# A change to a kernel

A Trainium2 kernel in raw Bass for eight cores. Each change is traced through the code before it is run; then its result is given, and at the end why.

## The inputs

From the reference program:

~~~python
kernel_name = 'mk_macaron_d1_jaxref_r8_722041'
_drawn_inputs = setup_inputs
def setup_inputs(seed: int=0):
    np.random.seed(seed)
    _w = jnp.asarray
    def _L0_attn_setup():
        import jax, jax.numpy as jnp
        import numpy as np
        import math
        B, T, C = (4, 256, 128)
        H, DQK, DV = (16, 64, 64)
        key = jax.random.key(seed)
        k1, k2, k3, k4, k5 = jax.random.split(key, 5)
        x_q = jax.random.normal(k1, (B, T, C), dtype=jnp.float32)
        w_q = jax.random.normal(k2, (H, DQK, C), dtype=jnp.float32) / math.sqrt(C)
        w_k = jax.random.normal(k3, (H, DQK, C), dtype=jnp.float32) / math.sqrt(C)
        w_v = jax.random.normal(k4, (H, DV, C), dtype=jnp.float32) / math.sqrt(C)
        w_o = jax.random.normal(k5, (DV * H, C), dtype=jnp.float32) / math.sqrt(C)
        return {'x_q': x_q, 'w_q': w_q, 'w_k': w_k, 'w_v': w_v, 'w_o': w_o}
    _L0_attn_in = _L0_attn_setup()
    def _L0_ffn_setup():
        import jax, jax.numpy as jnp
        import numpy as np
        DIM = 128
        def _reference_tuple_inner(x, W_r, W_k, W_v, mu_r, mu_k):
            B, T, C = x.shape
            x_prev = jnp.concatenate([jnp.zeros((B, 1, C), x.dtype), x[:, :-1, :]], axis=1)
            xr = mu_r * x + (1.0 - mu_r) * x_prev
            xk = mu_k * x + (1.0 - mu_k) * x_prev
            r = jax.nn.sigmoid(jnp.einsum('btc,dc->btd', xr, W_r))
            k = jnp.einsum('btc,dc->btd', xk, W_k)
            k_act = jnp.square(jax.nn.relu(k))
            out = r * jnp.einsum('btc,dc->btd', k_act, W_v)
            new_state = x[:, -1, :]
            return (out, new_state)
        key = jax.random.key(seed)
        ks = jax.random.split(key, 6)
        B, T, C = (8, 256, DIM)
        x = jax.random.normal(ks[0], (B, T, C), dtype=jnp.float32)
        s = 1.0 / np.sqrt(C)
        W_r = jax.random.uniform(ks[1], (C, C), jnp.float32, -s, s)
        W_k = jax.random.uniform(ks[2], (C, C), jnp.float32, -s, s)
        W_v = jax.random.uniform(ks[3], (C, C), jnp.float32, -s, s)
        mu_r = jax.random.uniform(ks[4], (C,), jnp.float32)
        mu_k = jax.random.uniform(ks[5], (C,), jnp.float32)
        return {'x': x, 'W_r': W_r, 'W_k': W_k, 'W_v': W_v, 'mu_r': mu_r, 'mu_k': mu_k}
    _L0_ffn_in = _L0_ffn_setup()
    _d = {'L0_attn_x_q': _L0_attn_in['x_q'], 'L0_attn_w_q': _L0_attn_in['w_q'], 'L0_attn_w_k': _L0_attn_in['w_k'], 'L0_attn_w_v': _L0_attn_in['w_v'], 'L0_attn_w_o': _L0_attn_in['w_o'], 'L0_ffn_W_r': _L0_ffn_in['W_r'], 'L0_ffn_W_k': _L0_ffn_in['W_k'], 'L0_ffn_W_v': _L0_ffn_in['W_v'], 'L0_ffn_mu_r': _L0_ffn_in['mu_r'], 'L0_ffn_mu_k': _L0_ffn_in['mu_k']}
    _x0 = _d['L0_attn_x_q']
    _d['L0_attn_x_q'] = jax.random.normal(jax.random.fold_in(jax.random.key(seed), 1), (1, 2048, 128), dtype=_x0.dtype)
    del _x0
    return _d
def setup_inputs(seed=0):
    import zlib
    import numpy as np
    out = dict(_drawn_inputs(seed))
    spreads = {}
    factors = {'L0_ffn_W_r': 3.316, 'L0_ffn_mu_r': 6.571}
    for name, (base, spread) in spreads.items():
        noise = np.random.default_rng([zlib.crc32(name.encode()), seed]).standard_normal(out[name].shape)
        drawn = base * np.exp(spread * noise) if base else spread * noise
        out[name] = jnp.asarray(drawn.astype(out[name].dtype))
    for name, factor in factors.items():
        out[name] = (out[name] * factor).astype(out[name].dtype)
    return out
~~~

## The kernel

This version passes the check below. Parts that the changes do not touch are left out, as marked.

~~~python
import numpy as np
import concourse.bass as bass
import concourse.mybir as mybir
from contextlib import ExitStack
C = 128
T = 2048
CORES = 8
H = 16
D = 64
PAIRS = H // 2
TB = 128
NB = T // TB
OWN = TB // CORES
LEAD = TB - OWN
OE = OWN + 1
CH = 512
RUN = H * OWN
NG = NB // 2
GC = 2 * RUN
HR = NB // 2
# ... lines 21 to 26 left out
TINY = 1e-30
NP = 4
NE = 3
NS = 3
Z_BANK, MX_BANKS, F_BANKS = 3, (4, 5), (6, 7)
Z_EXT_BANK = 7
WARM_BANK = Z_BANK
MW = C + 1
POOL_SHARE = 3 / 8
EXT = "ext"
HH = H // 2
GROUPS = [(r, r + 2, 0, H) for r in range(0, NB - 4, 2)]
GROUPS += [EXT, (NB - 4, NB, 0, HH), (NB - 4, NB, HH, H)]
EXT_AT = GROUPS.index(EXT)
def group_runs(g):
    return (0, NB) if g == EXT else g[:2]
def run_width(g):
    return H if g == EXT else (g[3] - g[2]) * OWN
def group_width(g):
    return run_width(g) * (group_runs(g)[1] - group_runs(g)[0])
def group_units(m):
    r0, r1 = group_runs(GROUPS[m])
    w = run_width(GROUPS[m])
    return [(m, j, max(0, j - r0) * w, w if j >= r0 else 0) for j in range(r1)]
UNITS = []
# ... lines 52 to 59 left out
def pool_from(u):
    m, _, off, _ = UNITS[u]
    width = group_width(GROUPS[m])
# ... lines 63 to 68 left out
PIECES = [(m, t, k // CH, k, min(CH, n - k), edge) for m, g in enumerate(GROUPS)
# ... lines 70 to 73 left out
KEY_BLOCKS = [(0, 4), (4, 8), (8, 12), (12, 16)]
KEY_JOBS = range(len(KEY_BLOCKS))
# ... lines 76 to 78 left out
END_JOBS = (len(KEY_BLOCKS), len(KEY_BLOCKS) + 1)
JOBS = len(KEY_BLOCKS) + 2
Q_BLOCKS = [(0, 4), (4, 8), (8, 16)]
Q_USES = [(b0, b1, range(h, min(H, h + CH // (OE * (b1 - b0))))) for b0, b1 in Q_BLOCKS
          for h in range(0, H, CH // (OE * (b1 - b0)))]
# ... lines 84 to 153 stand in the diff
    ("pool", "diff"): MIXED, ("dve", "mix"): MIXED,
    ("act", "scale"): ACT_SCALED, ("dve", "shift"): ACT_SCALED,
    ("dve", "scale.a"): [job for job in range(JOBS) if job not in ACT_SCALED],
    ("dve", "edge"): [u for u, unit in enumerate(UNITS) if unit[3] > 0],
# ... lines 158 to 167 left out
def wait(eng, sem, n):
    if n > 0:
        eng.wait_ge(sem, n)
def macaron_kernel(nc, x_slab, w_ffn, mu, w_qk, w_vo, table, y):
# ... lines 172 to 174 left out
    with ctx:
        def sb(name, shape, dt=F32):
            return ctx.enter_context(nc.sbuf_tensor(name, shape, dt))
        def sem(name):
            return ctx.enter_context(nc.semaphore(name))
        xk = sb("xk", [128, NB, C])
        xo = sb("xo", [128, 2, C])
        xe = sb("xe", [NB, C])
# ... lines 183 to 192 left out
        qh, ql = sb("qh", [C, NB * RUN], F32R), sb("ql", [C, NB * RUN], F32R)
        e_parts = sb("e_parts", [C, 2, NB * H], F32R)
        eh, el = e_parts[:, 0, :], e_parts[:, 1, :]
        mrow = sb("mrow", [4, 2, TB], F32R)
# ... lines 197 to 204 stand in the diff
        gated = sb("gated", [128, CH])
        wf = sb("wf", [C, 3, C])
        wmix = sb("wmix", [C, 2, 2, C])
        mus = sb("mus", [C, 2])
        omu = sb("omu", [C, 2])
        wqk = sb("wqk", [128, 2, PAIRS, C])
# ... lines 211 to 216 stand in the diff
        bn = sb("bn", [128, 2, JOBS, 4, 6])
        mv = sb("mv", [128, 2, JOBS, 4, 2])
        ve = sb("ve", [128, 2, JOBS, 4])
        rs = sb("rs", [128, 2, JOBS, 4])
        nmr = sb("nmr", [128, len(KEY_JOBS), 4])
# ... lines 222 to 233 stand in the diff
        mask_k = sb("mask_k", [128, RUN])
        mask_ke = sb("mask_ke", [128, H])
        warm = sb("warm", [128, 1])
        warm_in = sb("warm_in", [128, CH], BF16)
        ps = ctx.enter_context(nc.psum_tensor("ps", [128, 8, CH], F32))
        d_wf, d_mu, d_qk, d_vo, d_tab, d_out = (
            sem(n) for n in ("d_wf", "d_mu", "d_qk", "d_vo", "d_tab", "d_out"))
# ... lines 241 to 246 stand in the diff
            sem("s_" + n) for n in ("valid", "col", "xhp", "unit", "edge", "masked", "ze", "z_low", "z_first"))
        s_bn = {k: sem("s_bn" + k) for k in "ab"}
        s_mv = {k: sem("s_mv" + k) for k in "ab"}
        s_ve = {k: sem("s_ve" + k) for k in "ab"}
        s_rs = {k: sem("s_rs" + k) for k in "ab"}
        s_xn = {k: sem("s_xn" + k) for k in "ab"}
        s_xna = sem("s_xnact")
        s_nmr = sem("s_nmr")
        s_t1, s_xT, s_df, s_xm, s_k, s_relu, s_ka, s_r, s_gate, s_v, s_g, s_x1, s_t2, s_hi, s_lo, s_vh, s_vl = (
            sem("s_" + n) for n in ("t1", "xT", "df", "xm", "k", "relu", "ka", "r", "gate", "v", "g", "x1", "t2",
                                    "hi", "lo", "vh", "vl"))
# ... lines 258 to 265 stand in the diff
            if job in KEY_JOBS:
                b0, b1 = KEY_BLOCKS[job]
                if kind == "a":
                    return [(xk[:, b, :], xn[:, job % 2, b - b0, :]) for b in range(b0, b1)]
# ... lines 270 to 284 left out
        def keys_job(block):
            return next(job for job, (_, b1) in enumerate(KEY_BLOCKS) if block < b1)
        def ffn_bank(step, job):
            banks = {0: (0, 1, 2, 3, 0), 1: (4, 5, 6, 7, 4), END_JOBS[1]: (2, 3, 6, 7, 0)}
            return banks.get(job, (6, 7, 6, 7, 6))[("T1", "K", "R", "V", "T2").index(step)]
        def fold_banks(kind, n):
            return ((4, 5), (6, 7))[n] if kind == "G" else F_BANKS
# ... lines 292 to 311 stand in the diff
                return [parts[:, :].rearrange("c (r q) -> c r q", q=H) for parts in (eh, el)]
            return [parts[:, :].rearrange("c (r q) -> c r q", q=RUN)[:, g[0]:g[1], g[2] * OWN:g[3] * OWN]
                    for parts in (qh, ql)]
        def tile_columns(m, tile):
# ... lines 316 to 318 left out
            run, part = divmod(tile, (g[3] - g[2]) // HH)
# ... lines 320 to 327 left out
        def q_parts(main, ext, n):
            b0, b1, heads = Q_USES[n]
# ... lines 330 to 332 left out
            to = main[:, b0 * RUN:b1 * RUN].rearrange("c (r h p) -> c h r p", h=H, p=OWN)[:, hs, :, :]
# ... lines 334 to 340 left out
        def _(sp):
            def slab(job):
                b0, b1 = KEY_BLOCKS[job]
                sp.dma_start(xk[:, b0:b1, :], x_slab[:, b0:b1, :]).then_inc(d_x[job], 16)
            for step, n in program_of("sp"):
                if step == "slab":
                    slab(n)
                elif step == "mus":
                    sp.dma_start(mus[:, :], mu).then_inc(d_mu, 16)
                elif step == "wf":
                    sp.dma_start(wf[:, :, :], w_ffn).then_inc(d_wf, 16)
                elif step == "tab":
                    sp.dma_start(tab[:, :], table).then_inc(d_tab, 16)
                elif step == "wqk":
                    sp.dma_start(wqk[:, :, :, :], w_qk).then_inc(d_qk, 16)
                elif step == "wvo":
                    sp.dma_start(wvo[:, :, :, :], w_vo).then_inc(d_vo, 16)
                elif step == "own":
                    sp.wait_ge(s_x1, n + 1)
                    b0, b1 = KEY_BLOCKS[n]
                    for b in range(b0, b1):
# ... lines 362 to 367 stand in the diff
                    row = columns(n)[0][0:1, :, :]
                    if run_width(GROUPS[n]) != TB:
                        row = (eh[0:1, :] if GROUPS[n] == EXT else qh[0:1, GROUPS[n][0] * RUN:GROUPS[n][1] * RUN])\
                            .rearrange("o (r t) -> o r t", t=TB)
                    sp.dma_start(row.bitcast(F32), mrow[0:tiles, n % 2, :].bitcast(F32)).then_inc(d_row[n], 16)
                else:
                    sp.wait_ge(s_x1, END_JOBS[n] + 1)
                    sp.dma_start(y[n], xo[:, n, :]).then_inc(d_out, 16)
            sp.wait_ge(d_out, 32)
        @block.tensor
        def _(pe):
            readers = {}
            def take(bank, done, n):
                if bank in readers:
                    pe.wait_ge(*readers[bank])
                readers[bank] = (done, n)
                return ps[:, bank, :]
            for step, n in program_of("pe"):
# ... lines 386 to 393 left out
                elif step == "T1":
                    bank = take(ffn_bank("T1", n), s_xT, n + 1)
                    pe.wait_ge(*scaled("a", n))
                    for i, (_, tile) in enumerate(tiles_of("a", n)):
                        rows = tile.shape[0]
                        mm = pe.transpose(bank[:, i * TB:i * TB + rows], tile, ident[0:rows, 0:rows])
                    mm.then_inc(s_t1, 1)
                elif step in ("K", "R"):
                    bank = take(ffn_bank(step, n), s_relu if step == "K" else s_gate, n + 1)
                    w = 0 if step == "R" else 1
                    width = job_width(n)
# ... lines 405 to 481 left out
                elif step == "scores":
# ... lines 483 to 490 left out
                    width = group_width(GROUPS[m])
                    high, low = [part[:, off // run_width(GROUPS[m]):, :] for part in columns(m)]
                    to = by_run(bank[:, off:width], m)
# ... lines 494 to 496 left out
                    pe.matmul(to, xh[:, keys], low, start=False, stop=True).then_inc(s_sc, 1)
                elif step == "av":
# ... lines 499 to 501 left out
                    pe.wait_ge(s_vl, keys_job(j) + 1)
                    pe.wait_ge(s_ex, n + 1)
                    width = group_width(GROUPS[m])
                    to = ps[:, z_bank(m), off:width]
                    if GROUPS[m] == EXT:
                        pe.wait_ge(s_pd, n + 1)
                        pe.wait_ge(s_pp, n + 1)
                        both = ps[:, z_bank(m), :].rearrange("c (two q) -> c two q", two=2)[:, :, off:width]
                        pe.matmul(both, vh[:, j, :], p_parts[:, :, n % NP, off:width], start=n == FIRST[m], stop=False)
                        pe.matmul(to, vl[:, j, :], ph[:, n % NP, off:width], start=False, stop=n == LAST[m])\
                            .then_inc(s_av, 1)
                        continue
                    pe.matmul(to, vh[:, j, :], ph[:, n % NP, off:width], start=n == FIRST[m], stop=False)
                    pe.matmul(to, vl[:, j, :], ph[:, n % NP, off:width], start=False, stop=False)
                    pe.wait_ge(s_pd, n + 1)
                    pe.wait_ge(s_pp, n + 1)
# ... lines 518 to 536 stand in the diff
            act.activation(warm[:, :], minus_half[:, 0:1], ACT.Exp)
            for step, *rest in program_of("act"):
                n = rest[-1]
                if step == "scale":
                    act.wait_ge(s_nmr, ACT_SCALED.index(n) + 1)
                    wait(act, s_t1, n - 1)
# ... lines 543 to 545 left out
                elif step == "xT":
# ... lines 547 to 552 left out
                    else:
                        half = n - END_JOBS[0]
# ... lines 555 to 562 left out
                elif step == "relu":
                    width = job_width(n)
# ... lines 565 to 571 left out
                elif step == "tanh":
                    width = job_width(n)
# ... lines 574 to 577 left out
                elif step == "T2":
# ... lines 579 to 582 left out
                    first = max(0, min(b1 * TB, CH) - b0 * TB)
# ... lines 584 to 600 left out
                elif step in ("G", "M"):
                    act.wait_ge(s_G if step == "G" else s_M, n + 1)
                    for low, bank in enumerate(fold_banks(step, n)):
                        heads = fold_heads(n, low)
# ... lines 605 to 612 left out
                elif step == "row":
# ... lines 614 to 618 left out
                    to, frm = (qh[0:1, 0:GC], bank[0:1, :]) if n == 0 else \
                        (mrow[0:tiles, n % 2, :], bank[0:tiles, 0:TB])
                    act.activation(to, frm, ACT.Copy).then_inc(s_row, 1)
                elif step == "exp":
                    m, j, off, edge = UNITS[n]
                    act.wait_ge(s_sc, n + 1)
                    if edge:
                        act.wait_ge(s_masked, UNITS_EDGE[n])
                    wait(act, s_av, n - NP + 1)
                    bank = ps[:, n % NS, off:group_width(GROUPS[m])]
                    wait(act, s_pd, n - NE + 1)
                    wait(act, s_pp, n - NE + 1)
                    whole, tile = [(slice(None), n % ring, slice(off, group_width(GROUPS[m]))) for ring in (NE, NP)]
                    act.activation(prob[whole], bank, ACT.Exp, scale=SCALE)
                    act.activation(ph[tile], bank, ACT.Exp, scale=SCALE).then_inc(s_ex, 1)
                elif step == "z":
# ... lines 635 to 654 stand in the diff
            for step, *rest in program_of("dve"):
                n = rest[-1]
                if step == "stats":
                    kind = rest[0]
                    k = "ab".index(kind)
                    if kind == "b":
# ... lines 661 to 668 stand in the diff
                        mm = dve.bn_stats(bn[0:src.shape[0], k, n, i, :], src)
                    mm.then_inc(s_bn[kind], 1)
                    dve.wait_ge(s_bn[kind], n + 1)
                    for i in range(len(tiles)):
                        rows = tiles[i][0].shape[0]
                        mm = dve.bn_aggr(mv[0:rows, k, n, i, :], bn[0:rows, k, n, i, :])
                    mm.then_inc(s_mv[kind], 1)
                elif step == "scale":
# ... lines 677 to 679 left out
                    if kind == "a":
                        wait(dve, s_t1, n - 1)
                    for i, (src, to) in enumerate(tiles_of(kind, n)):
                        rows = src.shape[0]
# ... lines 684 to 690 left out
                elif step == "valid":
                    dve.wait_ge(d_tab, 16)
                    dve.tensor_copy(xv[:, 0, 0:1], tab[:, 0:1]).then_inc(s_valid, 1)
# ... lines 694 to 702 left out
                elif step == "update":
# ... lines 704 to 706 left out
                    width = job_width(n)
# ... lines 708 to 731 left out
                    dve.tensor_tensor(xl[:, at], ps[:, ffn_bank("T2", n), 0:job_width(n)], xh[:, at].bitcast(F32),
                                      ALU.subtract).then_inc(s_lo, 1)
# ... lines 734 to 738 left out
                elif step == "piece":
                    m, tile, part, k0, keys, edge = PIECES[n]
                    dve.wait_ge(s_mx, n + 1)
                    if edge < k0 + keys:
                        dve.wait_ge(s_mask, 2 if GROUPS[m] == EXT else 1)
                        start = max(edge, k0)
                        mask = (mask_e if GROUPS[m] == EXT else mask_q)[:, start - edge:k0 + keys - edge]
                        own = ps[:, mx_bank((step, n)), start - k0:keys]
                        dve.tensor_tensor(own, own, mask, ALU.add).then_inc(s_edge, 1)
                        dve.wait_ge(s_edge, PIECES_EDGE[n])
                    wait(dve, s_neg, m - 1)
                    dve.tensor_reduce(most[:, m % 2, tile, part:part + 1], ps[:, mx_bank((step, n)), 0:keys],
                                      AX.X, ALU.max).then_inc(s_rd, 1)
                elif step == "neg":
                    dve.wait_ge(s_rd, PIECES_TO[n] + 1)
                    wait(dve, s_rowt, n - 1)
# ... lines 755 to 760 left out
                elif step == "edge":
                    m, _, off, edge = UNITS[n]
                    dve.wait_ge(s_sc, n + 1)
                    dve.wait_ge(s_maskp, 1)
                    own = ps[:, n % NS, off:off + edge]
                    mask = mask_ke[:, :] if GROUPS[m] == EXT else mask_k[:, 0:edge]
# ... lines 767 to 773 stand in the diff
                    m, _, off, _ = UNITS[n]
                    dve.wait_ge(s_ex, n + 1)
# ... lines 776 to 811 stand in the diff
            pool.memset(ident[:, :], 0.0).then_inc(s_set, 1)
            pool.memset(minus_half[:, :], -0.5).then_inc(s_set, 1)
            pool.memset(xkT[:, 0:1], 0.0).then_inc(s_set, 1)
            pool.memset(xv[:, 1:, 0:1], 1.0).then_inc(s_set, 1)
            pool.memset(fo[:, :, C:MW], 0.0).then_inc(s_set, 1)
# ... lines 817 to 819 left out
            pool.memset(fo[0:1, :, C:MW], 1.0).then_inc(s_set, 1)
            for step, *rest in program_of("pool"):
# ... lines 822 to 842 left out
                elif step == "less":
                    if n < 2:
                        pool.wait_ge(d_qk, 16)
                        to, frm, column = (wqd, wkd)[n][:, :, :], wqk[:, n, :, :], wqk[:, n, :, 0:1]
                    else:
                        pool.wait_ge(d_vo, 16)
                        pool.tensor_copy(col_v[:, :], wvo[:, 0, :, 0]).then_inc(s_col, 1)
                        pool.wait_ge(s_col, 1)
                        to = frm = wvo[:, 0, :, :]
                        column = col_v[:, :, None]
                    pool.tensor_tensor(to, frm, column.to_broadcast([128, PAIRS, C]), ALU.subtract).then_inc(s_diff, 1)
                elif step == "masks":
# ... lines 855 to 861 left out
                    pool.affine_select(out=mask_k[:, :], in_=mask_k[:, :], compare_op=ALU.is_ge, fill=FARTHER,
                                       base=LEAD, pattern=[[0, H], [1, OWN]], channel_multiplier=-1)\
                        .then_inc(s_maskp, 1)
                elif step == "unit":
# ... lines 866 to 871 stand in the diff
                    pool.tensor_tensor(vl[:, b0:b1, :], xv[:, b0:b1, :], vh[:, b0:b1, :].bitcast(F32), ALU.subtract)\
                        .then_inc(s_vl, 1)
                elif step == "low_p":
                    m, _, off, _ = UNITS[n]
                    pool.wait_ge(s_ex, n + 1)
                    whole, tile = [(slice(None), n % ring, slice(pool_from(n), group_width(GROUPS[m])))
                                   for ring in (NE, NP)]
                    pool.tensor_tensor(pl[tile], prob[whole], ph[tile].bitcast(F32), ALU.subtract).then_inc(s_pp, 1)
def kernel(**inputs):
# ... lines 881 to 895 left out
    part = np.arange(128)
    maps = []
    for core in range(CORES):
        pads = LEAD - OWN * core
        slab = padded[OWN * core:OWN * core + T]
# ... lines 901 to 913 left out
~~~

## The check

Each version is built for the chip and then run in the instruction-level simulator with its race detector on. The run must end, and the outputs must be finite and agree with the reference within bounds. A version can fail by a data race, a semaphore race, a deadlock, NaN or inf, wrong values, a read of memory that it has not written, or a refusal by the build. The simulator fills memory that was never written with NaN and refuses most reads of bytes that still belong to an earlier tile.

## Change 1, to the kernel above

~~~diff
--- before.py
+++ after.py
@@ -84,70 +84,74 @@
 FOLDS = 2
 OP_HEADS = [range(0, 3), range(3, 6), range(6, 8), range(8, 10), range(10, 13), range(13, 16)]
 OP_USES = len(OP_HEADS)
-LAST_TILE_START = 3 * OP_USES - sum(heads[0] >= HH for heads in OP_HEADS)
-OP_TILES = (0, 2, 1)
+LAST_START = OP_USES - sum(heads[0] >= HH for heads in OP_HEADS)
+EARLY = HR * OWN + NB
+EARLY_GROUPS = [m for m, g in enumerate(GROUPS) if g == EXT or g[1] <= HR]
+EARLY_HEADS = [range(h, h + 4) for h in range(0, H, 4)]
+EARLY_BANK, BACK_BANK = 6, 7
 PROGRAMS = {
     "pe": """
-        warm warm warm T1 K R V T1 K R V T1 G G T2 T1 K Q R V T2 Q Q Q piece piece Q piece piece piece Q
-        T2 K piece piece R piece V row piece piece M row scores piece scores piece M piece scores piece
-        scores piece scores T2 piece av piece av piece scores Q row Q av piece piece av Q piece scores Q
-        piece av piece scores Q Q piece av scores scores scores row scores piece piece av av piece piece
-        av scores piece scores piece av piece av piece scores piece scores piece av piece scores piece
-        scores piece av piece scores row av piece av piece av scores piece scores piece scores av piece
-        piece scores av piece piece av av piece scores scores piece scores piece av row av av piece
-        scores piece av scores piece av piece scores scores av scores piece av av piece scores piece av
-        row scores piece scores piece av piece scores av piece scores piece av piece av piece oproj
-        piece scores piece scores piece av piece av piece scores scores piece piece scores av av row
-        piece av scores av av piece scores scores scores av piece scores av piece scores scores av piece
-        av av scores av scores av piece scores piece scores av scores av scores piece scores av scores
-        av piece piece av scores scores av piece av piece scores piece av av scores av scores av scores
-        scores scores av av piece piece scores scores av av scores scores piece av av scores scores av
-        av row scores av av scores scores scores av av av av av scores scores oproj scores av oproj
-        scores scores oproj oproj scores scores oproj oproj av av av oproj av scores oproj scores oproj
-        scores av oproj av av scores av oproj scores av scores oproj scores scores av oproj scores av av
-        av av av av oproj oproj oproj T1 oproj R K V T1 K R V
+        warm warm T1 K R V T1 R K G T1 V T2 G Q T1 K R T2 V Q Q Q piece Q piece piece warm piece Q T2
+        piece piece K piece R piece V row piece M row scores scores piece piece M piece piece scores
+        scores piece T2 av scores av piece piece scores Q av row piece Q piece av piece Q piece scores Q
+        scores piece Q piece av piece Q scores piece av scores scores row av av piece piece scores av
+        piece scores piece piece av scores piece piece av av piece scores piece av piece scores piece
+        scores piece scores piece piece av av row piece scores piece scores piece av av scores piece
+        piece scores scores av piece piece av scores piece av piece scores piece scores piece av av
+        piece av scores scores piece av row scores piece scores av piece av av piece scores scores
+        scores piece av piece scores piece av piece av piece scores scores piece piece av scores piece
+        piece av piece av piece scores piece scores piece av row scores piece av piece scores piece av
+        av piece scores row av piece piece scores av av scores piece av av scores piece scores scores av
+        av piece av scores piece scores scores av av av av piece scores scores scores piece av scores av
+        scores av piece scores av scores piece scores piece av piece scores piece scores av av av piece
+        scores scores av av av scores scores av scores av av scores piece av scores av scores scores av
+        row scores scores av scores av av scores scores av av scores av av scores av scores scores
+        scores av av scores scores early av early av early scores av early scores av av scores av scores
+        oproj av back scores scores av scores oproj av scores av scores av av av av oproj oproj oproj T1
+        oproj R K V T1 K R V
     """,
     "act": """
-        wmix xT relu scale xT tanh scale relu tanh scale xT G G T2 xT relu Q tanh T2 Q Q Q Q Q values T2
-        relu tanh values row row M exp exp values M exp T2 exp z Q row Q exp Q Q exp exp exp Q z Q exp
-        row exp exp exp exp exp values exp exp z row exp exp exp exp exp exp exp z exp exp row exp exp
-        exp exp exp exp row exp exp z exp exp exp exp exp exp exp row exp exp exp exp exp z exp exp exp
-        exp exp exp exp exp exp exp exp exp exp exp exp exp exp exp exp exp exp exp exp exp exp row exp
-        exp exp z exp exp exp exp z exp exp exp exp exp exp exp exp exp exp exp exp exp z xT tanh relu
-        xT relu tanh
+        wmix xT relu scale xT tanh scale tanh relu scale G xT T2 G xT Q relu tanh T2 Q Q Q Q Q T2 values
+        relu tanh row row M exp M exp exp T2 exp z Q row Q exp exp Q values Q exp values exp Q exp Q z
+        values row exp exp exp exp exp z exp exp exp row exp exp exp exp exp exp exp z exp exp exp exp
+        row exp exp exp exp exp z exp exp exp exp exp row exp exp row exp exp exp exp z exp exp exp exp
+        exp exp exp exp exp exp exp exp exp exp exp exp exp exp exp exp exp exp exp exp exp row exp exp
+        exp exp exp exp z exp z exp exp exp exp exp exp exp outT exp exp exp exp exp exp exp z xT tanh
+        relu xT relu tanh
     """,
     "dve": """
-        stats.a scale.a stats.a stats.a shift stats.a valid shift shift update stats.b update masks
-        scale.b mix stats.b low scale.b Q mix update low Q Q stats.b piece piece Q piece scale.b Q Q
-        piece piece low neg piece piece piece update piece neg piece stats.b edge piece piece edge piece
-        scale.b piece low_p low_p piece piece low piece neg piece low_p Q low_p Q piece edge piece piece
-        low_p edge Q Q piece low_p piece low_p piece Q neg low_p Q edge piece piece low_p low_p edge
-        piece piece low_p piece masks piece low_p piece piece low_p piece piece piece piece neg piece
-        low_p low_p piece low_p piece edge low_p piece piece low_p edge piece low_p piece piece low_p
-        piece low_p piece low_p piece low_p piece neg piece low_p piece low_p low_p piece low_p piece
-        low_p edge piece low_p edge piece low_p piece neg piece piece piece low_p low_p low_p piece
-        piece low_p piece piece low_p piece piece low_p piece low_p piece piece low_p piece piece piece
-        low_p neg edge edge low_p edge low_p low_p piece low_p piece edge low_p edge piece piece low_p
-        low_p low_p piece edge oproj piece low_p edge low_p edge low_p piece low_p edge piece low_p
-        low_p low_p piece low_p edge piece piece low_p edge piece low_p low_p edge piece low_p low_p
-        low_p edge low_p edge low_p piece edge piece low_p edge low_p low_p piece neg edge edge low_p
-        low_p low_p low_p edge edge edge low_p low_p edge low_p z low_p oproj low_p low_p oproj oproj
-        oproj oproj low_p low_p low_p oproj oproj oproj low_p low_p low_p low_p oproj oproj low_p low_p
-        oproj stats.a edge oproj edge low_p edge low_p edge low_p low_p low_p scale.a oproj oproj oproj
-        oproj oproj stats.a update scale.a update
+        masks stats.a scale.a valid stats.a stats.a shift shift stats.a update stats.b shift scale.b
+        update stats.b mix scale.b low Q mix low update Q Q stats.b piece Q piece Q piece scale.b piece
+        Q piece low piece piece neg piece update neg piece stats.b edge piece piece edge piece scale.b
+        low_p piece low_p piece low_p low piece piece neg edge low_p Q piece piece edge Q low_p low_p
+        piece Q piece Q piece piece piece low_p piece low_p neg Q edge Q inverse low_p piece piece piece
+        low_p edge piece piece low_p low_p piece piece low_p piece piece low_p low_p piece piece piece
+        low_p piece neg piece piece low_p edge piece piece low_p edge low_p masks piece piece low_p
+        low_p piece piece inverse piece low_p piece piece low_p low_p piece low_p neg piece piece low_p
+        edge piece edge low_p piece piece low_p low_p piece piece low_p piece piece low_p low_p piece
+        neg piece piece low_p piece piece piece low_p piece low_p low_p piece piece low_p low_p piece
+        piece piece neg inverse piece edge low_p edge low_p piece piece edge low_p low_p low_p low_p
+        edge piece edge low_p low_p piece low_p edge piece low_p low_p piece edge low_p piece low_p edge
+        low_p piece low_p edge low_p piece piece edge low_p piece piece edge low_p low_p piece low_p
+        low_p low_p edge low_p inverse edge low_p piece low_p low_p edge low_p piece edge neg low_p edge
+        edge low_p edge low_p edge low_p edge low_p low_p low_p edge low_p edge low_p low_p z inverse
+        low_p low_p low_p low_p low_p low_p low_p low_p low_p add stats.a low_p edge oproj low_p low_p
+        edge oproj edge low_p edge low_p low_p scale.a oproj oproj oproj oproj stats.a scale.a update
+        update
     """,
     "pool": """
-        masks rstd.a rstd.a rstd.a rstd.a less less rstd.b diff unit unit rstd.b diff rstd.b values less
-        rstd.b low_p low_p low_p low_p low_p low_p values low_p low_p low_p low_p low_p low_p low_p
-        low_p low_p low_p low_p low_p low_p low_p low_p low_p low_p values low_p low_p low_p low_p low_p
-        low_p values low_p low_p low_p low_p low_p low_p low_p low_p low_p low_p low_p low_p low_p low_p
+        masks rstd.a rstd.a rstd.a less less rstd.a rstd.b unit diff rstd.b unit diff rstd.b values less
+        rstd.b low_p low_p low_p low_p values low_p low_p low_p low_p low_p low_p low_p low_p low_p
+        low_p low_p low_p low_p values low_p low_p low_p low_p low_p low_p low_p low_p values low_p
+        low_p low_p low_p low_p low_p low_p low_p low_p low_p low_p low_p low_p norm low_p norm low_p
         low_p low_p low_p low_p low_p low_p low_p low_p low_p low_p low_p low_p low_p low_p low_p low_p
-        low_p low_p low_p low_p low_p low_p low_p low_p low_p low_p low_p low_p low_p low_p low_p low_p
-        low_p low_p low_p low_p low_p low_p low_p low_p low_p low_p low_p rstd.a low_p low_p low_p low_p
-        rstd.a
+        low_p low_p norm low_p low_p low_p low_p low_p low_p low_p low_p low_p low_p low_p low_p low_p
+        low_p low_p low_p low_p norm low_p norm low_p low_p low_p low_p low_p low_p low_p low_p low_p
+        low_p rstd.a low_p low_p low_p low_p rstd.a
     """,
     "sp": """
-        slab mus wf slab slab tab slab wqk wvo own own row row own row row row row own row row out out
+        mus slab tab wf slab slab wqk slab wvo row own row own row own row spread row spread row row
+        spread row spread spread own out out
     """,
 }
 NUMBERS = {
@@ -197,8 +201,9 @@
         prob = sb("prob", [128, NE, GC])
         p_parts = sb("p_parts", [128, 2, NP, GC], F32R)
         ph, pl = p_parts[:, 0, :, :], p_parts[:, 1, :, :]
-        zo = sb("zo", [C, 2, H, HR * OWN])
-        ze = sb("ze", [C, H, NB])
+        zc = sb("zc", [C, H, EARLY])
+        zo = sb("zo", [C, H, HR * OWN])
+        oT = sb("oT", [C, EARLY])
         relu = sb("relu", [C, CH])
         kact = sb("kact", [C, 2, CH])
         gate = sb("gate", [128, 2, CH])
@@ -211,6 +216,8 @@
         wvo = sb("wvo", [128, 2, PAIRS, C])
         wqd = sb("wqd", [128, PAIRS, C])
         wkd = sb("wkd", [128, PAIRS, C])
+        zr, zb = [wqk[rows, part, :, :].rearrange("p (two a) c -> p two (a c)", two=2)
+                  for rows, part in ((slice(0, 1), 0), (slice(None), 1))]
         col_v = sb("col_v", [128, PAIRS])
         fq = sb("fq", [C, H, C])
         fo = sb("fo", [C, H, MW])
@@ -222,12 +229,11 @@
         minus_half = sb("minus_half", [128, 4])
         most = sb("most", [128, 2, 4, 4])
         neg = sb("neg", [128, 2, 4])
-        den = sb("den", [128, H])
         odd = sb("odd", [128, C])
-        rz = sb("rz", [128, 3, H])
+        rz = sb("rz", [128, H])
         tab = sb("tab", [128, 4])
         ident = sb("ident", [128, 128])
-        count = zo[:, 1, 0:HR, :].rearrange("c h t -> c (h t)")
+        count = zo[:, 0:HR, :].rearrange("c h t -> c (h t)")
         mask_q = sb("mask_q", [128, OWN])
         mask_p = sb("mask_p", [1, LEAD])
         mask_e = xm[:, :, :].rearrange("c w t -> c (w t)")
@@ -241,6 +247,7 @@
         d_x = [sem(f"d_x{j}") for j in KEY_JOBS]
         d_row = [sem(f"d_row{m}") for m in range(len(GROUPS))]
         d_own = [sem(f"d_own{j}") for j in KEY_JOBS]
+        d_zb = [sem(f"d_zb{k}") for k in range(len(EARLY_GROUPS))]
         s_warm, s_ident, s_set, s_mix, s_mask, s_maskp, s_count, s_diff, s_tmp, s_tmpp = (
             sem("s_" + n) for n in ("warm", "ident", "set", "mix", "mask", "maskp", "count", "diff", "tmp", "tmpp"))
         s_valid, s_col, s_xhp, s_unit, s_edge, s_masked, s_ze, s_z_low, s_z_first = (
@@ -258,8 +265,10 @@
         s_G, s_Gev, s_M, s_Mev, s_q, s_qhi, s_qlo = (
             sem("s_" + n) for n in ("G", "Gev", "M", "Mev", "q", "qhi", "qlo"))
         s_mx, s_rd, s_neg, s_rowt, s_row = (sem("s_" + n) for n in ("mx", "rd", "neg", "rowt", "row"))
-        s_sc, s_ex, s_pd, s_pp, s_av, s_z, s_op, s_den, s_rz, s_acc = (
-            sem("s_" + n) for n in ("sc", "ex", "pd", "pp", "av", "z", "op", "den", "rz", "acc"))
+        s_sc, s_ex, s_pd, s_pp, s_av, s_z, s_op, s_rz, s_acc = (
+            sem("s_" + n) for n in ("sc", "ex", "pd", "pp", "av", "z", "op", "rz", "acc"))
+        s_den, s_zr, s_zn, s_early, s_outT, s_back, s_add = (
+            sem("s_" + n) for n in ("den", "zr", "zn", "early", "outT", "back", "add"))
         SUMS = H + 1
         SET_ALL = 6
         def tiles_of(kind, job):
@@ -292,20 +301,22 @@
         def q_bank(n):
             return (1, 2)[n] if n < 2 else F_BANKS[n % 2]
         def op_bank(n):
-            return F_BANKS[n % 2] if n < 2 * OP_USES else (6, 7, 4, 5, 0, 1)[n % OP_USES]
+            return (6, 7, 4, 5, 0, 1)[n]
         def fold_heads(n, low):
             first = H // FOLDS * n
             return range(first + low, first + H // FOLDS, 2)
-        def op_heads(n):
-            return OP_HEADS[n % OP_USES]
+        def early_sums(m):
+            if GROUPS[m] == EXT:
+                return zc[:, :, HR * OWN:EARLY]
+            r0, r1 = group_runs(GROUPS[m])
+            return zc[:, :, r0 * OWN:r1 * OWN]
+        def by_head(columns_, m):
+            return columns_[:, 0:group_width(GROUPS[m])].rearrange("k (h t) -> k h t", h=H)
         def sums_done(m):
             return (s_ze, 1) if GROUPS[m] == EXT else (s_z, sum(g != EXT for g in GROUPS[:m + 1]))
         def weighted_sums(n):
-            t, heads = OP_TILES[n // OP_USES], op_heads(n)
-            if t == 2:
-                return EXT_AT
             return max(m for m, g in enumerate(GROUPS)
-                       if g != EXT and g[0] // HR == t and g[2] <= heads[0] < g[3])
+                       if g != EXT and g[0] >= HR and g[2] <= OP_HEADS[n][0] < g[3])
         def columns(m):
             g = GROUPS[m]
             if g == EXT:
@@ -362,6 +373,12 @@
                         half, r = divmod(b, HR)
                         sp.dma_start(xo[r * OWN:(r + 1) * OWN, half, :], xk[LEAD:TB, b, :]).then_inc(d_own[n], 16)
                     sp.dma_start(xe[b0:b1, :], xk[LEAD - 1:LEAD, b0:b1, :]).then_inc(d_own[n], 16)
+                elif step == "spread":
+                    sp.wait_ge(s_zr, n + 1)
+                    wait(sp, s_zn, n - 1)
+                    width = group_width(GROUPS[EARLY_GROUPS[n]])
+                    sp.dma_start(zb[:, n % 2, 0:width], zr[:, n % 2, 0:width][:, None, :].to_broadcast([1, 128, width]))\
+                        .then_inc(d_zb[n], 16)
                 elif step == "row":
                     sp.wait_ge(s_row, n + 1)
                     tiles = group_width(GROUPS[n]) // TB
@@ -518,19 +535,30 @@
                     pe.matmul(to, vh[:, j, :], pl[:, n % NP, off:width], start=False, stop=n == LAST[m])\
                         .then_inc(s_av, 1)
                 elif step == "oproj":
-                    t = OP_TILES[n // OP_USES]
-                    heads = op_heads(n)
-                    bank = take(op_bank(n), s_acc, SUMS * (n // OP_USES) + heads[-1] + 1)
-                    if n == LAST_TILE_START:
+                    heads = OP_HEADS[n]
+                    bank = take(op_bank(n), s_acc, heads[-1] + 1)
+                    if n == LAST_START:
                         pe.wait_ge(s_z_first, 1)
                     else:
                         pe.wait_ge(*sums_done(weighted_sums(n)))
                     pe.wait_ge(s_Mev, FOLDS)
                     for i, h in enumerate(heads):
-                        left = ze[:, h, :] if t == 2 else zo[:, t, h, :]
-                        mm = pe.matmul(bank[0:left.shape[1], i * MW:(i + 1) * MW], left, fo[:, h, :],
-                                       start=True, stop=True)
+                        mm = pe.matmul(bank[:, i * MW:(i + 1) * MW], zo[:, h, :], fo[:, h, :], start=True, stop=True)
                     mm.then_inc(s_op, 1)
+                elif step == "early":
+                    if n == 0:
+                        take(EARLY_BANK, s_outT, 1)
+                    pe.wait_ge(s_zn, len(EARLY_GROUPS))
+                    pe.wait_ge(s_Mev, FOLDS)
+                    for h in EARLY_HEADS[n]:
+                        mm = pe.matmul(ps[:, EARLY_BANK, 0:EARLY], fo[:, h, 0:C], zc[:, h, :], start=h == 0,
+                                       stop=h == H - 1)
+                    mm.then_inc(s_early, 1)
+                elif step == "back":
+                    bank = take(BACK_BANK, s_add, 2)
+                    pe.wait_ge(s_outT, 1)
+                    pe.transpose(bank[:, 0:TB], oT[:, 0:TB], ident[:, :])
+                    pe.transpose(bank[0:NB, TB:2 * TB], oT[:, TB:EARLY], ident[:, :]).then_inc(s_back, 1)
         @block.scalar
         def _(act):
             act.wait_ge(s_set, SET_ALL)
@@ -635,20 +663,25 @@
                     act.wait_ge(s_av, LAST[n] + 1)
                     g = GROUPS[n]
                     if g == EXT:
-                        act.activation(ze[:, :, :].rearrange("c h r -> c r h"),
+                        act.activation(early_sums(n).rearrange("c h r -> c r h"),
                                        ps[:, z_bank(n), NB * H:2 * NB * H].rearrange("c (r h) -> c r h", h=H), ACT.Copy)\
                             .then_inc(s_z_low, 1)
                         continue
-                    half, r = divmod(g[0], HR)
-                    if half:
+                    if n in EARLY_GROUPS:
+                        to = early_sums(n).rearrange("c h (r p) -> c r h p", p=OWN)
+                    else:
                         act.wait_ge(s_mask, 2)
-                    to = zo[:, half, g[2]:g[3], :].rearrange("c h (r p) -> c r h p", p=OWN)[:, r:r + g[1] - g[0], :, :]
+                        to = zo[:, g[2]:g[3], (g[0] - HR) * OWN:(g[1] - HR) * OWN]\
+                            .rearrange("c h (r p) -> c r h p", p=OWN)
                     sums = ps[:, z_bank(n), :].rearrange("c (r h p) -> c r h p", r=g[1] - g[0], p=OWN)
                     first = 0
                     if n == len(GROUPS) - 1:
-                        first = len(op_heads(LAST_TILE_START))
+                        first = len(OP_HEADS[LAST_START])
                         act.activation(to[:, :, 0:first, :], sums[:, :, 0:first, :], ACT.Copy).then_inc(s_z_first, 1)
                     act.activation(to[:, :, first:, :], sums[:, :, first:, :], ACT.Copy).then_inc(s_z, 1)
+                elif step == "outT":
+                    act.wait_ge(s_early, len(EARLY_HEADS))
+                    act.activation(oT[:, :], ps[:, EARLY_BANK, 0:EARLY], ACT.Copy).then_inc(s_outT, 1)
         @block.vector
         def _(dve):
             dve.wait_ge(s_set, SET_ALL)
@@ -661,8 +694,10 @@
                         dve.wait_ge(s_x1, n + 1)
                     elif n in KEY_JOBS:
                         dve.wait_ge(d_x[n], 16)
+                    elif n == END_JOBS[0]:
+                        dve.wait_ge(s_add, 2)
                     else:
-                        dve.wait_ge(s_acc, SUMS * (2 if n == END_JOBS[0] else 3))
+                        dve.wait_ge(s_acc, SUMS)
                     tiles = tiles_of(kind, n)
                     for i in range(len(tiles)):
                         src = stat_input(kind, n, i)
@@ -767,7 +802,7 @@
                     dve.tensor_tensor(own, own, mask, ALU.add).then_inc(s_masked, 1)
                 elif step == "z":
                     dve.wait_ge(s_z_low, 1)
-                    to = ze[:, :, :].rearrange("c h r -> c r h")
+                    to = early_sums(n).rearrange("c h r -> c r h")
                     dve.tensor_tensor(to, ps[:, z_bank(n), 0:NB * H].rearrange("c (r h) -> c r h", h=H), to, ALU.add)\
                         .then_inc(s_ze, 1)
                 elif step == "low_p":
@@ -776,36 +811,43 @@
                     whole, tile = [(slice(None), n % ring, slice(off, pool_from(n))) for ring in (NE, NP)]
                     dve.tensor_tensor(pl[tile], prob[whole], ph[tile].bitcast(F32), ALU.subtract).then_inc(s_pd, 1)
                 elif step == "oproj":
-                    t = OP_TILES[n // OP_USES]
-                    heads = op_heads(n)
-                    x = xe[:, :] if t == 2 else xo[:, t, :]
-                    rows = x.shape[0]
-                    bank = ps[0:rows, op_bank(n), 0:len(heads) * MW].rearrange("p (h m) -> p h m", m=MW)
-                    inverse = rz[0:rows, t, heads[0]:heads[-1] + 1]
-                    if n % OP_USES == 0:
-                        for job in KEY_JOBS if t else KEY_JOBS[:keys_job(HR - 1) + 1]:
+                    heads = OP_HEADS[n]
+                    x = xo[:, 1, :]
+                    bank = ps[:, op_bank(n), 0:len(heads) * MW].rearrange("p (h m) -> p h m", m=MW)
+                    if n == 0:
+                        for job in KEY_JOBS:
                             dve.wait_ge(d_own[job], 16 * (KEY_BLOCKS[job][1] - KEY_BLOCKS[job][0] + 1))
                     dve.wait_ge(s_op, n + 1)
-                    if t == 2:
-                        dve.tensor_scalar(den[0:rows, heads[0]:heads[-1] + 1], bank[:, :, C], TINY, None, ALU.max)\
-                            .then_inc(s_den, 1)
-                        dve.wait_ge(s_den, n % OP_USES + 1)
-                        dve.reciprocal(inverse, den[0:rows, heads[0]:heads[-1] + 1]).then_inc(s_rz, 1)
-                    else:
-                        dve.reciprocal(inverse, bank[:, :, C]).then_inc(s_rz, 1)
+                    dve.reciprocal(rz[:, heads[0]:heads[-1] + 1], bank[:, :, C]).then_inc(s_rz, 1)
                     dve.wait_ge(s_rz, n + 1)
-                    done = SUMS * (n // OP_USES)
                     for i, h in enumerate(heads):
-                        wait(dve, s_acc, done + h - 1)
-                        by = rz[0:rows, t, h:h + 1]
+                        wait(dve, s_acc, h - 1)
                         if h == 1:
-                            dve.tensor_scalar(odd[0:rows, :], bank[:, i, 0:C], by, None, ALU.mult).then_inc(s_acc, 1)
+                            dve.tensor_scalar(odd[:, :], bank[:, i, 0:C], rz[:, h:h + 1], None, ALU.mult)\
+                                .then_inc(s_acc, 1)
                         else:
-                            to = odd[0:rows, :] if h % 2 else x
-                            dve.scalar_tensor_tensor(to, bank[:, i, 0:C], by, to, ALU.mult, ALU.add).then_inc(s_acc, 1)
+                            to = odd[:, :] if h % 2 else x
+                            dve.scalar_tensor_tensor(to, bank[:, i, 0:C], rz[:, h:h + 1], to, ALU.mult, ALU.add)\
+                                .then_inc(s_acc, 1)
                     if heads[-1] == H - 1:
-                        dve.wait_ge(s_acc, done + H)
-                        dve.tensor_tensor(x, x, odd[0:rows, :], ALU.add).then_inc(s_acc, 1)
+                        dve.wait_ge(s_acc, H)
+                        dve.tensor_tensor(x, x, odd[:, :], ALU.add).then_inc(s_acc, 1)
+                elif step == "inverse":
+                    m = EARLY_GROUPS[n]
+                    dve.wait_ge(*sums_done(m))
+                    if n > 1:
+                        dve.wait_ge(d_zb[n - 2], 16)
+                    sums = early_sums(m)[0:1, :, :]
+                    if GROUPS[m] == EXT:
+                        dve.tensor_scalar(sums, sums, TINY, None, ALU.max).then_inc(s_den, 1)
+                        dve.wait_ge(s_den, 1)
+                    dve.reciprocal(by_head(zr[:, n % 2, :], m), sums).then_inc(s_zr, 1)
+                elif step == "add":
+                    for job in KEY_JOBS:
+                        dve.wait_ge(d_own[job], 16 * (KEY_BLOCKS[job][1] - KEY_BLOCKS[job][0] + 1))
+                    dve.wait_ge(s_back, 1)
+                    dve.tensor_tensor(xo[:, 0, :], xo[:, 0, :], ps[:, BACK_BANK, 0:TB], ALU.add).then_inc(s_add, 1)
+                    dve.tensor_tensor(xe[:, :], xe[:, :], ps[0:NB, BACK_BANK, TB:2 * TB], ALU.add).then_inc(s_add, 1)
         @block.gpsimd
         def _(pool):
             pool.memset(warm_in[:, :], 0.0).then_inc(s_warm, 1)
@@ -866,6 +908,11 @@
                     pool.wait_ge(s_Gev, n + 1)
                     per = H // FOLDS
                     pool.memset(fq[0:1, per * n:per * n + per, 0:1], UNIT).then_inc(s_unit, 1)
+                elif step == "norm":
+                    m = EARLY_GROUPS[n]
+                    pool.wait_ge(d_zb[n], 16)
+                    sums = early_sums(m)
+                    pool.tensor_tensor(sums, sums, by_head(zb[:, n % 2, :], m), ALU.mult).then_inc(s_zn, 1)
                 elif step == "values":
                     pool.wait_ge(s_vh, n + 1)
                     b0, b1 = KEY_BLOCKS[n]
~~~

### Trace

1. Hunks in order.
- Constants: `LAST_START`, `EARLY` = 8·16+16 = 144, `EARLY_GROUPS`, `EARLY_HEADS`, banks 6 and 7.
- Programs reordered; new steps `early`, `back`, `outT`, `inverse`, `add`, `norm`, `spread`; one `warm` moved.
- Buffers: `zc`, smaller `zo`, `oT`; `zr`, `zb` alias `wqk`; `den` gone, `rz` reshaped, `count` taken from the new `zo`.
- Semaphores: `d_zb` (5), `s_zr`, `s_zn`, `s_early`, `s_outT`, `s_back`, `s_add`.
- Helpers `op_bank`, `early_sums`, `by_head`, `weighted_sums`.
- SP `spread`; PE `oproj`, `early`, `back`; ACT `z`, `outT`; DVE stats wait, `z`, `oproj`, `inverse`, `add`; Pool `norm`.

2. Groups. `GROUPS` is (0,2),(2,4),(4,6),(6,8),(8,10),(10,12), EXT, then two halves of (12,16). `g[1] <= HR` gives `EARLY_GROUPS` = [0,1,2,3,6]. Units number 2,4,6,8,10,12,16,16,16 = 90. The programs hold 5 `inverse`, 5 `norm`, 5 `spread`, 4 `early`, 6 `oproj` on each side, one `back`, one `outT`, one `add`. All counts agree.

3. Does every byte of `zc` get written? Groups 0..3 write columns 0:32, 32:64, 64:96, 96:128 for all 16 heads. EXT writes 128:144, first by ACT Copy, then by the DVE add after `s_z_low`. Full cover.

4. Alias shapes. `wqk[0:1, 0, :, :]` is [1,8,128], giving [1,2,512]. Group width is 2·256 = 512, or 256 for EXT. `by_head` gives [.,16,32] or [.,16,16], equal to the `early_sums` slices. Is `wqk` still needed? Printed readers are `less` 0 and 1, on Pool, signalled by `s_diff`. `inverse` 0 waits for `s_z` 1, which follows `s_av`, the scores and the projections built from the fold. If the fold (lines left out) reads `wqk` directly, it also precedes those scores. Closed.

5. Two-slot ring. `inverse` n waits `d_zb[n - 2]`, so slot n%2 of `zr` was read. `spread` n waits `s_zn` ≥ n−1, meaning norms 0..n−2 are done; for n=2 that is norm 0, for n=4 norms up to 2. Each `d_zb[n]` has one DMA and a full wait of 16, the completion condition stated in the Trainium skill's DMA page. The source has a zero step inside partition 0 and the destination takes partitions from its leading dim; no destination element is named twice. Element counts match, 128·512. Closed.

6. EXT denominator: DVE clamps row 0 by `TINY`, waits `s_den` 1, then inverts. Pool's `norm` overwrites row 0 only after the spread, hence after the reciprocal. Padding rows are 0 times 1e30, still 0. Pool operands are all SBUF.

7. Mathematics. `early` computes sum over h of `fo[:, h, 0:C]`ᵀ·`zc[:, h, :]`, a [128,144] fp32 result of 576 bytes, one bank. Only h=0 starts the group. Between the four `early` steps PE issues only `av` (bank 3 for the late group) and `scores` (banks 0..2), so no other start clears bank 6. Normalizing before the projection replaces scaling after it. The transposes give [128,128] and [16,128]; token order r·16+p matches `xo[r * OWN:...]`, and `xe` has 16 rows.

8. Bank 7 reuse by `back`. EXT sums sit in bank 7 and are read by ACT and DVE. `back` waits `s_outT` 1, which follows `s_early` 4, then `s_zn` 5, then `inverse` 4, then DVE `z`. Both readers are ordered. `oproj` 0 reuses bank 6 behind `(s_outT, 1)`, `oproj` 1 bank 7 behind `(s_add, 2)`.

9. Deadlock around `spread` on SP. SP order is rows 1..4, spread 0, row 5, spread 1, rows 6 and 7, spread 2, row 8, spreads 3 and 4. DVE has issued 8 low_p before inverse 0, and 21 before inverse 1; unit 20 is in group 4, whose row 4 precedes spread 0. Row 5 needs neg 5, just after inverse 1, and nothing before it needs norm 1. Inverse 2 stands right after neg 7, at 38 low_p. Neg 8 comes at 65, whereas Pool reaches norm 3 at 74. Closed.

10. Norm 4 on Pool: 15 low_p remain after it, so 75 stand before. Inverse 4 on DVE also follows 75 low_p and `z`; ACT's EXT `z` follows 75 exps. Exp 74 needs only `s_pp` 73 and `s_av` 71. PE issues 76 `av` before `early` 0; av 75 needs Pool low_p 75, right after norm 4, which depends on no later av. Closed.

11. The tail. Before `oproj` 0 PE has 85 scores and 82 av. ACT reaches `outT` after 83 exps; exp 82 needs `s_av` 79, `s_pd` 80. DVE `add` follows 84 low_p: low_p 83 needs exp 83, which follows `outT` and needs `s_av` 80. `back` precedes nothing DVE needs first. Edge 86 waits `s_sc` 87, met by the two scores after `back`. `oproj` 1 on PE follows 88 scores; exp 86 needs `s_av` 83, met before `back`. DVE edge 87 needs `s_sc` 88, also met. Closed.

12. Final projection. `LAST_START` = 6−3 = 3; heads 8,9 give `first` = 2. `weighted_sums(0)` is 7, so `s_z` 7, covering groups 4 and 5. For n=3 `s_z_first` suffices for (12,16), and earlier groups were waited for at n=0. Stats of job 4 waits `s_add` 2, of job 5 `SUMS` = 17. `own` 3 on SP comes last, but its only new readers, `add` and `oproj`, wait for `d_own`.

13. `count` in `zo[:, 0:HR, :]` is overwritten by late groups only behind `act.wait_ge(s_mask, 2)`; early groups go to `zc`.

14. The early reordering. G0 takes banks 4,5 after T1 1, R1, K1; ACT has xT1, tanh1, relu1 before G. G1 takes 6,7 after T1 2 and V1; ACT's xT2 and DVE's update 1 precede what needs G1. ACT's xT 3 stands before Q 0, and PE's Q 0 needs no ACT Q, so T1 3 is reached. No cycle appears.

15. The moved `warm` writes bank 3, last read by job 0's update. T2 0 on PE already followed that update through scale.b. Its own lines, and `mx_bank`, are left out, so whether a piece is in bank 3 then is not shown.

16. Space: `zc` 9216 + `zo` 8192 + `oT` 576 = 17984 bytes against 17408; minus 64 and 128 gives +384 bytes. Small.

17. Weighing: no fault follows from printed lines. The riskiest new access is the broadcast into `zb` over `wqk`, closed by `wait(sp, s_zn, n - 1)` and the `s_zr` chain; the residual risk is the mid-stream `warm` and hidden bank choice. The forecast is a pass.

Verdict before the run: it passes the check (chance of passing: 84 in 100).

### Result

The version passed the check. It also gave the right result on a Trainium2 chip.

## Why change 1 passed

A near version deadlocked:

~~~text
DeadlockException: Deadlock detected!
simulate(): machine quiescent with 23 timeline(s) still parked — deadlock:
  core 0 I-115: parked on SemWait { wait: SyncWait { sync_type: semaphore, id: 170, ant_name: Some("s_x1"), wait_mode: sem_ge_imm, wait_value: Some(5), wait_reg: None }, receive_overhead_ns: 0 }
  core 0 I-1814: parked on SemWait { wait: SyncWait { sync_type: semaphore, id: 201, ant_name: Some("s_outT"), wait_mode: sem_ge_imm, wait_value: Some(1), wait_reg: None }, receive_overhead_ns: 29 }
[cut]
~~~

From that version to this one:

~~~diff
--- before.py
+++ after.py
@@ -92,65 +92,65 @@
 PROGRAMS = {
     "pe": """
-        warm warm warm T1 K R V T1 K R V T1 G G T2 T1 K Q R V T2 Q Q Q piece piece Q piece piece piece Q
-        T2 K piece piece R piece V row piece piece M row scores piece scores piece M piece scores piece
-        scores piece scores T2 piece av piece av piece scores Q row Q av piece piece av Q piece scores Q
-        piece av piece scores Q Q piece av scores scores scores row scores piece piece av av piece piece
-        av scores piece scores piece av piece av piece scores piece scores piece av piece scores piece
-        scores piece av piece scores row av piece av piece av scores piece scores piece scores av piece
-        piece scores av piece piece av av piece scores scores piece scores piece av row av av piece
-        scores piece av scores piece av piece scores scores av scores piece av av piece scores piece av
-        row scores piece scores piece av piece scores av piece scores piece av piece av piece piece
-        scores piece scores piece av piece av piece scores scores piece piece scores av av row piece av
-        scores av av piece scores scores scores av piece scores av piece scores scores av piece av av
-        scores av scores av piece scores piece scores av scores av scores piece scores av scores av
-        piece piece av scores scores av piece av piece scores piece av av scores av scores av scores
-        scores scores av av piece piece scores scores av av scores scores piece av av scores scores av
-        av row scores av av scores scores scores av av av av av scores scores scores av scores scores
-        scores scores early av av av early av scores early scores early scores av back av av scores av
-        scores av scores oproj scores scores av oproj scores av av av av av av oproj oproj oproj T1
+        warm warm T1 K R V T1 R K G T1 V T2 G Q T1 K R T2 V Q Q Q piece Q piece piece warm piece Q T2
+        piece piece K piece R piece V row piece M row scores scores piece piece M piece piece scores
+        scores piece T2 av scores av piece piece scores Q av row piece Q piece av piece Q piece scores Q
+        scores piece Q piece av piece Q scores piece av scores scores row av av piece piece scores av
+        piece scores piece piece av scores piece piece av av piece scores piece av piece scores piece
+        scores piece scores piece piece av av row piece scores piece scores piece av av scores piece
+        piece scores scores av piece piece av scores piece av piece scores piece scores piece av av
+        piece av scores scores piece av row scores piece scores av piece av av piece scores scores
+        scores piece av piece scores piece av piece av piece scores scores piece piece av scores piece
+        piece av piece av piece scores piece scores piece av row scores piece av piece scores piece av
+        av piece scores row av piece piece scores av av scores piece av av scores piece scores scores av
+        av piece av scores piece scores scores av av av av piece scores scores scores piece av scores av
+        scores av piece scores av scores piece scores piece av piece scores piece scores av av av piece
+        scores scores av av av scores scores av scores av av scores piece av scores av scores scores av
+        row scores scores av scores av av scores scores av av scores av av scores av scores scores
+        scores av av scores scores early av early av early scores av early scores av av scores av scores
+        oproj av back scores scores av scores oproj av scores av scores av av av av oproj oproj oproj T1
         oproj R K V T1 K R V
     """,
     "act": """
-        wmix xT relu scale xT tanh scale relu tanh scale xT G G T2 xT relu Q tanh T2 Q Q Q Q Q values T2
-        relu tanh values row row M exp exp values M exp T2 exp z Q row Q exp Q Q exp exp exp Q z Q exp
-        row exp exp exp exp exp values exp exp z row exp exp exp exp exp exp exp z exp exp row exp exp
-        exp exp exp exp row exp exp z exp exp exp exp exp exp exp row exp exp exp exp exp z exp exp exp
-        exp exp exp exp exp exp exp exp exp exp exp exp exp exp exp exp exp exp exp exp exp exp row exp
-        exp exp z exp exp exp exp z exp exp exp exp exp exp exp exp exp exp exp exp exp outT z xT tanh
+        wmix xT relu scale xT tanh scale tanh relu scale G xT T2 G xT Q relu tanh T2 Q Q Q Q Q T2 values
+        relu tanh row row M exp M exp exp T2 exp z Q row Q exp exp Q values Q exp values exp Q exp Q z
+        values row exp exp exp exp exp z exp exp exp row exp exp exp exp exp exp exp z exp exp exp exp
+        row exp exp exp exp exp z exp exp exp exp exp row exp exp row exp exp exp exp z exp exp exp exp
+        exp exp exp exp exp exp exp exp exp exp exp exp exp exp exp exp exp exp exp exp exp row exp exp
+        exp exp exp exp z exp z exp exp exp exp exp exp exp outT exp exp exp exp exp exp exp z xT tanh
         relu xT relu tanh
     """,
     "dve": """
-        stats.a scale.a stats.a stats.a shift stats.a valid shift shift update stats.b update masks
-        scale.b mix stats.b low scale.b Q mix update low Q Q stats.b piece piece Q piece scale.b Q Q
-        piece piece low neg piece piece piece update piece neg piece stats.b edge piece piece edge piece
-        scale.b piece low_p low_p piece piece low piece neg piece low_p Q low_p Q piece edge piece piece
-        low_p edge Q Q piece low_p piece low_p piece Q neg low_p Q edge piece piece low_p low_p edge
-        piece piece low_p piece masks piece low_p piece piece low_p piece piece piece piece neg piece
-        low_p low_p piece low_p piece edge low_p piece piece low_p edge piece low_p piece piece low_p
-        piece low_p piece low_p piece low_p inverse piece neg piece low_p piece low_p low_p piece low_p
-        piece low_p edge piece low_p inverse edge piece low_p piece neg piece piece piece low_p low_p
-        low_p piece piece inverse low_p piece piece low_p piece piece low_p piece low_p piece piece
-        low_p piece piece inverse piece low_p neg edge edge low_p edge low_p low_p piece low_p piece
-        edge low_p edge piece piece low_p low_p low_p piece edge piece low_p edge low_p edge low_p piece
-        low_p edge piece low_p low_p low_p piece low_p edge piece piece low_p edge piece low_p low_p
-        edge piece low_p low_p low_p edge low_p edge low_p piece edge piece low_p edge low_p low_p piece
-        neg edge edge low_p low_p low_p low_p edge edge edge low_p low_p edge low_p z inverse low_p
-        low_p low_p low_p low_p low_p low_p low_p low_p low_p low_p low_p add stats.a edge oproj edge
-        low_p edge low_p edge low_p low_p low_p scale.a oproj oproj oproj oproj oproj stats.a update
-        scale.a update
+        masks stats.a scale.a valid stats.a stats.a shift shift stats.a update stats.b shift scale.b
+        update stats.b mix scale.b low Q mix low update Q Q stats.b piece Q piece Q piece scale.b piece
+        Q piece low piece piece neg piece update neg piece stats.b edge piece piece edge piece scale.b
+        low_p piece low_p piece low_p low piece piece neg edge low_p Q piece piece edge Q low_p low_p
+        piece Q piece Q piece piece piece low_p piece low_p neg Q edge Q inverse low_p piece piece piece
+        low_p edge piece piece low_p low_p piece piece low_p piece piece low_p low_p piece piece piece
+        low_p piece neg piece piece low_p edge piece piece low_p edge low_p masks piece piece low_p
+        low_p piece piece inverse piece low_p piece piece low_p low_p piece low_p neg piece piece low_p
+        edge piece edge low_p piece piece low_p low_p piece piece low_p piece piece low_p low_p piece
+        neg piece piece low_p piece piece piece low_p piece low_p low_p piece piece low_p low_p piece
+        piece piece neg inverse piece edge low_p edge low_p piece piece edge low_p low_p low_p low_p
+        edge piece edge low_p low_p piece low_p edge piece low_p low_p piece edge low_p piece low_p edge
+        low_p piece low_p edge low_p piece piece edge low_p piece piece edge low_p low_p piece low_p
+        low_p low_p edge low_p inverse edge low_p piece low_p low_p edge low_p piece edge neg low_p edge
+        edge low_p edge low_p edge low_p edge low_p low_p low_p edge low_p edge low_p low_p z inverse
+        low_p low_p low_p low_p low_p low_p low_p low_p low_p add stats.a low_p edge oproj low_p low_p
+        edge oproj edge low_p edge low_p low_p scale.a oproj oproj oproj oproj stats.a scale.a update
+        update
     """,
     "pool": """
-        masks rstd.a rstd.a rstd.a rstd.a less less rstd.b diff unit unit rstd.b diff rstd.b values less
-        rstd.b low_p low_p low_p low_p low_p low_p values low_p low_p low_p low_p low_p low_p low_p
-        low_p low_p low_p low_p low_p low_p low_p low_p low_p low_p values low_p low_p low_p low_p low_p
-        low_p values low_p low_p low_p low_p low_p low_p low_p norm low_p low_p low_p low_p low_p norm
-        low_p low_p low_p low_p low_p norm low_p low_p low_p low_p low_p norm low_p low_p low_p low_p
+        masks rstd.a rstd.a rstd.a less less rstd.a rstd.b unit diff rstd.b unit diff rstd.b values less
+        rstd.b low_p low_p low_p low_p values low_p low_p low_p low_p low_p low_p low_p low_p low_p
+        low_p low_p low_p low_p values low_p low_p low_p low_p low_p low_p low_p low_p values low_p
+        low_p low_p low_p low_p low_p low_p low_p low_p low_p low_p low_p low_p norm low_p norm low_p
         low_p low_p low_p low_p low_p low_p low_p low_p low_p low_p low_p low_p low_p low_p low_p low_p
-        low_p low_p low_p low_p norm low_p low_p low_p low_p low_p low_p low_p low_p low_p low_p low_p
-        rstd.a low_p low_p low_p low_p rstd.a
+        low_p low_p norm low_p low_p low_p low_p low_p low_p low_p low_p low_p low_p low_p low_p low_p
+        low_p low_p low_p low_p norm low_p norm low_p low_p low_p low_p low_p low_p low_p low_p low_p
+        low_p rstd.a low_p low_p low_p low_p rstd.a
     """,
     "sp": """
-        slab mus wf slab slab tab slab wqk wvo own own row row own row row row spread spread row spread
-        spread own row row spread out out
+        mus slab tab wf slab slab wqk slab wvo row own row own row own row spread row spread row row
+        spread row spread spread own out out
     """,
 }
~~~

The rule comes from the code: each engine runs its program string in order, and a `wait_ge` holds everything queued behind it. The easiest place to break was the order of `outT` on ACT against `back` on PE. `back` waits with `pe.wait_ge(s_outT, 1)`, and each `exp` waits with `act.wait_ge(s_sc, n + 1)` and `wait(act, s_av, n - NP + 1)`.

In the near version ACT's program has `exp exp exp outT z` with no `exp` after it, so all 90 `exp` precede `outT`. Its PE program has 84 `scores` and 79 `av` before `back`, and six `scores` and eleven `av` behind it. ACT could issue 83 `exp`; `exp` 83 then needed `s_av` 80, an `av` that sat behind a `back` waiting for `outT`. With that `av` supplied, `exp` 84 would still have needed a score behind `back`. The message fits: a timeline parked on `s_outT` at 1 (PE's `back`: in the printed code only PE waits on `s_outT`, and `back` is the first step there to do so) and one on `s_x1` at 5, which is likely SP's output wait, `END_JOBS[n] + 1` for n = 0.

The passing version has `outT` after 83 `exp`, with seven behind it, and 85 `scores` and 83 `av` before `back`. `exp` 82 needs `s_sc` 83, `s_av` 79, and `s_pd` and `s_pp` 80. The `early` steps need `s_zn` 5. Pool's fifth `norm` follows 76 `low_p`, and DVE's fifth `inverse` follows 75, all reachable before `outT`. DVE's `add` follows 84 `low_p`, whose last `exp` stands just after `outT` and needs from PE only `s_sc` 84 and `s_av` 80. No cycle remains.

The trace in hindsight. The forecast was right. Step 11 decided it, with counts for PE, ACT and DVE that recount correctly.

Step 9 is false in "Pool reaches norm 3 at 74": 75 `low_p` precede it. Step 10 is false in "15 low_p remain after it, so 75 stand before": 14 remain and 76 precede. It is also false in "av 75 needs Pool low_p 75, right after norm 4": that `low_p` stands right before norm 4. And it is false in "Exp 74 needs only `s_pp` 73": with `NE` = 3 the wait `n - NE + 1` is for 72, on `s_pd` as well as on `s_pp`. The conclusions survive the corrections.

Steps 4, 14 and 15 rested partly on left-out lines: whether the fold reads `wqk`, the first `Q`, and the bank state at the moved `warm`. The passing run settles these for the simulator, and the chip gave the right result.

To carry over. When per-engine program strings are reordered around a new cross-engine handoff such as `early`, `outT`, `back`, count the `scores`, `exp`, `av` and `low_p` on each side of it. Check that nothing ahead of the producer needs work queued behind the consumer's wait.
